# A change to a kernel

A Trainium2 kernel in Tile for eight cores. Each change is traced through the code before it is run; then its result is given, and at the end why.

## The inputs

From the reference program:

~~~python
kernel_name = 'mk_adaln_d1_jaxref_r8_7c14a1'
~~~

The reference program's inputs, by name, type and shape, before any split over the cores:

~~~text
L0_attn_x: bfloat16 [8, 512, 128]
L0_attn_A: bfloat16 [64, 64]
L0_attn_Bw: bfloat16 [64, 128]
L0_attn_Bb: bfloat16 [64]
L0_attn_Cw: bfloat16 [128, 64]
L0_attn_Cb: bfloat16 [128]
L0_attn_Dw: bfloat16 [128, 128]
L0_attn_Db: bfloat16 [128]
L0_attn_W_ih: bfloat16 [384, 128]
L0_attn_b_ih: bfloat16 [384]
L0_attn_W_hh: bfloat16 [384, 128]
L0_attn_b_hh: bfloat16 [384]
L0_attn_proj_w: bfloat16 [128, 128]
L0_attn_proj_b: bfloat16 [128]
L0_attn_gate_w: bfloat16 [2, 128]
L0_attn_gate_b: bfloat16 [2]
L0_ffn_gate_w: bfloat16 [8, 128]
L0_ffn_w1: bfloat16 [8, 128, 512]
L0_ffn_b1: bfloat16 [8, 512]
L0_ffn_w2: bfloat16 [8, 512, 128]
L0_ffn_b2: bfloat16 [8, 128]
L0_c: bfloat16 [8, 128]
L0_wmod: bfloat16 [128, 768]
~~~

## The kernel

This version passes the check below.

~~~python
from contextlib import ExitStack
from concourse import mybir
import concourse.bass as bass
from concourse.masks import make_identity
F32 = mybir.dt.float32
BF = mybir.dt.bfloat16
F16 = mybir.dt.float16
I32 = mybir.dt.int32
AF = mybir.ActivationFunctionType
ALU = mybir.AluOpType
AX = mybir.AxisListType
ET = mybir.EngineType
CORES = ("core_a", "core_b", "hbm")
T = 512
D = 128
NG = 12
WU = 24
C = 8
NJ = 32
TOL_G = 2.0 ** -3.5
TOL_S = 2.0 ** -4
def input_shard_spec():
    return {"L0_attn_x": (CORES, None, None), "L0_c": (CORES, None)}
def kernel(tc, ins, outs):
    nc = tc.nc
    out = outs[0]
    g = lambda n: ins["L0_attn_" + n]
    te, ve, se, gp, sy = nc.tensor, nc.vector, nc.scalar, nc.gpsimd, nc.sync
    with ExitStack() as ctx:
        cp = ctx.enter_context(tc.tile_pool(name="const", bufs=1))
        wk = ctx.enter_context(tc.tile_pool(name="work", bufs=2))
        pp = ctx.enter_context(tc.tile_pool(name="psum", bufs=1, space=bass.MemoryType.PSUM))
        def bank(tag, shape, dt=F32):
            return pp.tile(shape, dt, name=tag, tag=tag)
        def toks(i, off=0):
            lo = off + 256 * (i // 2) + i % 2
            return slice(lo, lo + 255, 2)
        def load(eng, name, shape, src):
            t = cp.tile(shape, BF, name=name)
            dst = t[:].rearrange("p (a b) d -> p a (b d)", b=2) if name == "x" else t[:]
            eng.dma_start(out=dst, in_=src)
            return t
        order = tc.manual_schedule(engines={ET.PE, ET.Activation, ET.DVE, ET.Pool})
        order.__enter__()
        zer = cp.tile([128, 4, 128], F16, name="zer")
        ve.memset(zer[:], 0.0)
        eps = cp.tile([128, 1], F32, name="eps")
        ve.memset(eps[:], 1e-5)
        x = load(sy, "x", [128, 4, D], ins["L0_attn_x"][0].rearrange("(a p b) d -> p a b d", p=128, b=2).rearrange("p a b d -> p a (b d)"))
        wmod = load(gp, "wmod", [128, 768], ins["L0_wmod"][:, :])
        wih = load(se, "wih", [128, 3, D], g("W_ih")[:, :].rearrange("(c p) d -> p c d", p=128))
        ccol = load(sy, "ccol", [128, 1], ins["L0_c"][0].unsqueeze(1))
        se.preload_act_table_set("natural_log_exp_and_others")
        whh = load(se, "whh", [128, 3, D], g("W_hh")[:, :].rearrange("(c p) d -> p c d", p=128))
        bih = load(sy, "bih", [1, 384], g("b_ih")[:].unsqueeze(0))
        bhh = load(sy, "bhh", [1, 384], g("b_hh")[:].unsqueeze(0))
        sBw = load(sy, "sBw", [64, D], g("Bw")[:, :])
        sA = load(sy, "sA", [64, 2, 64], g("A")[:, :].unsqueeze(1).to_broadcast([64, 2, 64]))
        bbr = load(sy, "bbr", [1, 2, 64], g("Bb")[:].unsqueeze(0).unsqueeze(0).to_broadcast([1, 2, 64]))
        idb = cp.tile([128, 128], BF, name="idb")
        make_identity(nc, idb[:])
        sDw = load(sy, "sDw", [128, D], g("Dw")[:, :])
        sPw = load(sy, "sPw", [128, D], g("proj_w")[:, :])
        sCw = load(sy, "sCw", [128, 2, 64], g("Cw")[:, :].unsqueeze(1).to_broadcast([128, 2, 64]))
        sgw = load(sy, "sgw", [2, D], g("gate_w")[:, :])
        cbr = load(sy, "cbr", [1, D], g("Cb")[:].unsqueeze(0))
        dbr = load(sy, "dbr", [1, D], g("Db")[:].unsqueeze(0))
        pbr = load(sy, "pbr", [1, D], g("proj_b")[:].unsqueeze(0))
        gbr = load(sy, "gbr", [1, 2], g("gate_b")[:].unsqueeze(0))
        fgw = load(sy, "fgw", [8, D], ins["L0_ffn_gate_w"][:, :])
        b1r = load(sy, "b1r", [32, D], ins["L0_ffn_b1"][:, :].rearrange("e (c p) -> (e c) p", p=128))
        b2r = load(sy, "b2r", [8, D], ins["L0_ffn_b2"][:, :])
        w2 = load(sy, "w2", [128, 32, D], ins["L0_ffn_w2"][:, :, :].rearrange("e (c p) h -> p (e c) h", p=128))
        w1 = load(sy, "w1", [128, 8, 512], ins["L0_ffn_w1"][:, :, :].rearrange("e h f -> h e f"))
        ones = cp.tile([1, D], BF, name="ones")
        gp.memset(ones[:], 1.0)
        half = cp.tile([1, 1], BF, name="half")
        gp.memset(half[:], 0.5)
        idh = cp.tile([128, 128], F16, name="idh")
        gp.tensor_copy(idh[:], idb[:])
        atb = cp.tile([128, 128], BF, name="atb")
        gp.memset(atb[:], 0.0)
        bxp = cp.tile([128, WU + 256], F16, name="bxp")
        G = [cp.tile([128, T + 2], F16, name=f"G{i}") for i in range(2)]
        for t_ in G:
            gp.memset(t_[:, 0:2], 0.0)
        GL = G[(NG - 1) % 2]
        INJ = cp.tile([128, 4, 4, 128], F16, name="INJ")
        nw = cp.tile([128, 192], F16, name="nw")
        idf = cp.tile([128, 128], F32, name="idf")
        w8 = cp.tile([128, 8], F32, name="w8")
        oneb = cp.tile([128, 1], BF, name="oneb")
        nid = nw[:, 64:192]
        gp.memset(nw[:], 0.0)
        gp.tensor_scalar(nid, idh[:], -1.0, None, ALU.mult)
        gp.tensor_copy(idf[:], idb[:])
        for e in range(8):
            gp.memset(w8[:, e:e + 1], float(8 - e))
        gp.memset(oneb[:], 1.0)
        zt = [[cp.tile([128, 130], F16, name=f"z{j}_{q}") for q in range(2)] for j in range(4)]
        for j in range(4):
            for q in range(2):
                gp.memset(zt[j][q][:, 0:2], 0.0)
        hT = cp.tile([128, T], F16, name="hT")
        wihT = cp.tile([128, 3, D], BF, name="wihT")
        whhT = cp.tile([128, 3, D], BF, name="whhT")
        bwT = cp.tile([128, 64], BF, name="bwT")
        oW = cp.tile([128, 3, D], F16, name="oW")
        cwT, dwT, pwT = oW[:, 0, :], oW[:, 1, :], oW[:, 2, :]
        gwT = cp.tile([128, 2], BF, name="gwT")
        fb_ = cp.tile([128, 40], F32, name="fb_")
        fgT, b1T = fb_[:, 0:8], fb_[:, 8:40]
        modc = cp.tile([128, 4], F32, name="modc")
        bcol = cp.tile([128, 7], F32, name="bcol")
        gab = cp.tile([128, 2, D], F32, name="gab")
        gaB, gbB = gab[:, 0, :], gab[:, 1, :]
        gx = cp.tile([128, 4, 2], F32, name="gx")
        ybr = cp.tile([1, 2, D], F16, name="ybr")
        w2g = cp.tile([128, 32, D], BF, name="w2g")
        b2g = cp.tile([8, D], F16, name="b2g")
        S = cp.tile([128, 256], F16, name="S")
        Sw = cp.tile([128, NJ], F16, name="Sw")
        Shi = cp.tile([128, 256], BF, name="Shi")
        Slo = cp.tile([128, 256], BF, name="Slo")
        st = cp.tile([128, 4, 6], F32, name="st")
        mv = cp.tile([128, 4, 2], F32, name="mv")
        sd = cp.tile([128, 4], F32, name="sd")
        rs = cp.tile([128, 4], F32, name="rs")
        xn = cp.tile([128, 4, D], F16, name="xn")
        csb = cp.tile([128, 128], F16, name="csb")
        cc_ = cp.tile([128, 3], F32, name="cc_")
        def keep_clock(n, tag="X3"):
            warm = bank(tag, [128, 512])
            for _ in range(n):
                te.matmul(warm[:], zer[:, 0, :], zer[:].rearrange("p a b -> p (a b)"), start=True, stop=True)
        keep_clock(5)
        wtp = bank("ZA", [128, 3, D], BF)
        for k in range(3):
            te.transpose(wtp[:, k, :], wih[:, k, :], idb[:])
        wtq = bank("s0", [128, 3, D], BF)
        for k in range(3):
            te.transpose(wtq[:, k, :], whh[:, k, :], idb[:])
        keep_clock(2)
        for i in range(4):
            ve.bn_stats(st[:, i, :], x[:, i, :])
        ve.tensor_scalar(cc_[:, 0:1], ccol[:], -80.0, None, ALU.max)
        for i in range(4):
            ve.bn_aggr(mv[:, i, :], st[:, i, :])
        se.activation(cc_[:, 1:2], cc_[:, 0:1], AF.Exp, scale=-1.0)
        se.activation(sd[:], mv[:, :, 1], AF.Ln, bias=eps[:])
        ve.tensor_copy(wihT[:, 0:2, :], wtp[:, 0:2, :])
        ve.tensor_scalar(cc_[:, 1:2], cc_[:, 1:2], 1.0, None, ALU.add)
        ve.tensor_copy(wihT[:, 2, :], wtp[:, 2, :])
        ve.reciprocal(cc_[:, 2:3], cc_[:, 1:2])
        ve.tensor_scalar(csb[:], ccol[:].to_broadcast([128, 128]), cc_[:, 2:3], None, ALU.mult)
        se.activation(rs[:], sd[:], AF.Exp, scale=-0.5)
        se.preload_act_table_set("silu_and_others")
        mcp = bank("X0", [128, 16])
        for k, j in enumerate((1, 0, 4, 3)):
            if k % 2 == 0:
                te.matmul(mcp[:, k:k + 1], ones[:], ones[:, 0:1], start=True, stop=False)
            te.matmul(mcp[:, k:k + 1], wmod[:, j * D:(j + 1) * D], csb[:, 0:1], start=k % 2 == 1, stop=True)
        mbp = bank("X2", [128, 256])
        te.matmul(mbp[:, 0:128], csb[:], wmod[:, 256:384], start=True, stop=True)
        te.matmul(mbp[:, 128:256], csb[:], wmod[:, 640:768], start=True, stop=True)
        xtp = bank("ZB", [128, T], F16)
        for i in range(4):
            ve.tensor_scalar(xn[:, i, :], x[:, i, :], mv[:, i, 0:1], rs[:, i:i + 1], ALU.subtract, ALU.mult)
            te.transpose(xtp[:, i * D:(i + 1) * D], xn[:, i, :], idh[:])
            if i == 2:
                ve.tensor_copy(modc[:], mcp[:, 0:4])
        mcq = bank("X1", [128, 16])
        one_, hf_ = ones[:, 0:1], half[:, 0:1]
        col = lambda row, q: row[:, q * D:(q + 1) * D]
        for k, (rows, wt) in enumerate((
                ((col(bih, 0), col(bhh, 0)), one_), ((col(bih, 1), col(bhh, 1)), one_), ((col(bih, 2),), one_),
                ((col(bhh, 2),), hf_), ((bbr[:].rearrange("o a b -> o (a b)"),), one_),
                ((col(bih, 0), col(bhh, 0)), hf_), ((col(bih, 1), col(bhh, 1)), hf_))):
            for m, row in enumerate(rows):
                te.matmul(mcq[:, k:k + 1], row, wt, start=m == 0, stop=m == len(rows) - 1)
        se.copy(bcol[:], mcq[:, 0:7])
        se.copy(whhT[:, 0:2, :], wtq[:, 0:2, :])
        stp = bank("s1", [128, 128], BF)
        te.transpose(stp[:, 64:128], sBw[:], idb[0:64, 0:64])
        te.transpose(stp[:, 0:64], sA[:].rearrange("m a k -> m (a k)"), idb[0:64, 0:64])
        keep_clock(1)
        ile = lambda ap: ap.rearrange("d (q p) -> d p q", q=2)
        two = lambda ap: ap.rearrange("d (p q) -> d p q", q=2)
        ve.tensor_scalar(two(hT[:, 0:256]), ile(xtp[:, 0:256]), modc[:, 0:1], modc[:, 1:2], ALU.mult, ALU.add)
        se.activation(two(hT[:, 256:512]), ile(xtp[:, 256:512]), AF.Identity, bias=modc[:, 1:2], scale=modc[:, 0:1])
        ve.tensor_scalar(whhT[:, 2, :], wtq[:, 2, :], 0.5, None, ALU.mult)
        ve.tensor_copy(bwT[:], stp[:, 64:128])
        ve.tensor_copy(atb[0:64, 0:64], stp[0:64, 0:64])
        ve.tensor_copy(atb[64:128, 64:128], stp[64:128, 0:64])
        sg = cp.tile([128, 256], F32, name="sg")
        ab = cp.tile([128, 256], F32, name="ab")
        mbs = cp.tile([128, 256], F32, name="mbs")
        state = [None]
        step_no = [-WU]
        live = {}
        last = []
        def ssm_pe():
            s = step_no[0]
            if s >= C:
                return
            if "ssm" not in live:
                live["ssm"] = bank("s1", [128, 2, NJ])
            p = live["ssm"][:, s % 2, :]
            i0 = WU + s
            te.matmul(p, idh[:], bxp[:, i0:i0 + 8 * (NJ - 1) + 1:8], start=True, stop=state[0] is None)
            if state[0] is not None:
                te.matmul(p, atb[:], state[0], start=False, stop=True)
            live["p"] = p
        def ssm_act():
            s = step_no[0]
            if s >= C:
                return
            step_no[0] += 1
            if s >= 0:
                o = S[:, s:s + 8 * (NJ - 1) + 1:8]
            elif s == -1:
                o = Sw[:]
            else:
                o = wk.tile([128, NJ], F16, name="ss")[:]
            last.append(se.activation(o, live["p"], AF.Silu))
            state[0] = o
        first = cp.tile([128, 2, 4, 128], F16, name="first")
        X = {}
        Z = [bank(z_, [128, 4, 128]) for z_ in ("ZA", "ZB")]
        U = {}
        NU = 4 * NG
        def unit(u):
            if u not in U:
                j = u % 4
                U[u] = {q: wk.tile([128, 128], F16, name=f"{q}{j}")[:] for q in ("tr", "tz", "zc", "pm", "nn")}
                U[u]["z"] = zt[j][(u // 4) % 2]
                if u < 4:
                    U[u]["tr"], U[u]["tz"] = first[:, 0, u, :], first[:, 1, u, :]
            return U[u]
        def zr(u, q):
            return Z[(u + 1 + q) % 2][:, 2 * ((u % 4) // 2) + q, :]
        def pe_inj(u):
            if 4 <= u < NU:
                if u % 4 not in X:
                    X[u % 4] = bank(f"X{u % 4}", [128, 2, 128])
                te.matmul(X[u % 4][:], idh[:], INJ[:, u % 4, 0:2, :], start=True, stop=False, skip_group_check=True)
        def keep_warm(u, n):
            for _ in range(n):
                te.matmul(X[u % 4][:], zer[:, 0, :], zer[:, 0:2, :], start=False, stop=False, skip_group_check=True)
        def pe_w(u):
            if 4 <= u < NU:
                k, j = u // 4, u % 4
                hp = G[(k - 1) % 2][:, 128 * j + 1:128 * j + 129]
                te.matmul(X[j][:, 1, :], whhT[:, 0, :], hp, start=False, stop=False, skip_group_check=True)
                te.matmul(X[j][:, 0, :], whhT[:, 2, :], hp, start=False, stop=True, skip_group_check=True)
        def pe_wz(u):
            if 4 <= u < NU:
                k, j = u // 4, u % 4
                hp = G[(k - 1) % 2][:, 128 * j + 1:128 * j + 129]
                te.matmul(zr(u, 0), idh[:], INJ[:, j, 2, :], start=True, stop=False, skip_group_check=True)
                te.matmul(zr(u, 0), whhT[:, 1, :], hp, start=False, stop=True, skip_group_check=True)
        def act_r(u):
            if 4 <= u < NU:
                j, t_ = u % 4, unit(u)
                se.activation(t_["tr"], X[j][:, 1, :], AF.Tanh, scale=0.5)
        def act_z(u):
            if 4 <= u < NU:
                j, t_ = u % 4, unit(u)
                se.activation(t_["tz"], zr(u, 0), AF.Tanh, scale=0.5)
        def pool_zc(u):
            if 0 <= u < NU:
                gp.tensor_scalar(unit(u)["zc"], unit(u)["tz"], -0.5, 0.5, ALU.mult, ALU.add)
        def pool_zz(u):
            if 0 <= u < NU:
                gp.tensor_scalar(unit(u)["z"][:, 2:130], unit(u)["tz"], 0.5, 0.5, ALU.mult, ALU.add)
        def dve_pm(u):
            if 4 <= u < NU:
                j, t_ = u % 4, unit(u)
                ve.scalar_tensor_tensor(t_["pm"], t_["tr"], 1.0, X[j][:, 0, :], ALU.add, ALU.mult)
            elif u < 4:
                ve.tensor_scalar(unit(u)["pm"], unit(u)["tr"], 1.0, bcol[:, 3:4], ALU.add, ALU.mult)
        def pe_injn(u):
            if 0 <= u < NU:
                te.matmul(zr(u, 1), idh[:], INJ[:, u % 4, 3, :], start=True, stop=False, skip_group_check=True)
        def pe_pm(u):
            if 0 <= u < NU:
                te.matmul(zr(u, 1), idh[:], unit(u)["pm"], start=False, stop=True, skip_group_check=True)
        def act_n(u):
            if 0 <= u < NU:
                last.append(se.activation(unit(u)["nn"], zr(u, 1), AF.Tanh))
        def dve_b(u):
            if 0 <= u:
                t_, lo = unit(u), 128 * (u % 4)
                ve.tensor_tensor(G[(u // 4) % 2][:, lo + 2:lo + 130], t_["zc"], t_["nn"], ALU.mult)
        def dve_scan(u):
            if 0 <= u:
                g_ = G[(u // 4) % 2][:, 128 * (u % 4) + 1:128 * (u % 4) + 130]
                ve.tensor_tensor_scan(g_, unit(u)["z"][:, 1:130], g_, 0.0, ALU.mult, ALU.add)
        flag = cp.tile([1, 1], I32, name="flag")
        def okays():
            ve.tensor_scalar(okb[:], okt[:], 1.0, None, ALU.is_le)
        def decide():
            tot = bank("X1", [1, 1])
            for q in range(3):
                live["tot"] = te.matmul(tot[:], okb[:, q:q + 1], oneb[:], start=q == 0, stop=q == 2)
            last.append(se.copy(flag[:], tot[:]))
        extra = {}
        def later(n, f):
            extra.setdefault(n, []).append(f)
        gt = cp.tile([128, 4, 2], F32, name="gt")
        cpb = cp.tile([1, 2, D], F32, name="cpb")
        def prep(n):
            if n == 2:
                tw = live["tw"] = bank("s0", [128, 512], BF)
                te.transpose(tw[:, 384:386], sgw[:], idb[0:2, 0:2])
                te.transpose(tw[:, 0:128], sCw[:].rearrange("f a s -> f (a s)"), idb[:])
                gp.tensor_scalar(sg[:], mbs[:], 0.0, 2.0, ALU.is_ge, ALU.mult)
            elif n == 3:
                te.transpose(live["tw"][:, 128:256], sDw[:], idb[:])
                te.transpose(live["tw"][:, 256:384], sPw[:], idb[:])
                te.transpose(live["tw"][:, 386:394], fgw[:], idb[0:8, 0:8])
                te.transpose(live["tw"][:, 394:426], b1r[:], idb[0:32, 0:32])
            elif n == 4:
                ve.tensor_copy(gwT[:], live["tw"][:, 384:386])
                gp.tensor_scalar(sg[:], sg[:], -1.0, None, ALU.add)
            elif n == 7:
                gp.tensor_tensor(ab[:], mbs[:], sg[:], ALU.mult)
            elif n == 6:
                ve.tensor_copy(fb_[:], live["tw"][:, 386:426])
            elif n == 9:
                gp.tensor_scalar(ab[:], ab[:], 0.25, None, ALU.max)
            elif n == 12:
                gp.tensor_tensor(gab[:].rearrange("p a d -> p (a d)"), ab[:], sg[:], ALU.mult)
            elif 14 <= n < 17:
                q = n - 14
                ve.tensor_tensor(oW[:, q, :], live["tw"][:, q * D:(q + 1) * D], gaB, ALU.mult)
                if n == 16:
                    gp.tensor_tensor(cpb[:, 0, :], cbr[:], dbr[:], ALU.add)
            elif n == 18:
                p = live["gp"] = bank("s0", [128, 4, 2])
                te.matmul(p[:], ones[:], gbr[:].unsqueeze(1).to_broadcast([1, 4, 2]), start=True, stop=False, skip_group_check=True)
                for i in range(4):
                    te.matmul(p[:, i, :], hT[:, toks(i)], gwT[:], start=False, stop=True, skip_group_check=True)
                gp.tensor_copy(cpb[:, 1, :], pbr[:])
            elif n == 19:
                se.activation(gt[:], live["gp"][:], AF.Tanh, scale=0.5)
            elif n == 20:
                ve.tensor_scalar(gx[:], gt[:], 0.5, 0.5, ALU.mult, ALU.add)
                gp.tensor_tensor(ybr[:, 0, :], cpb[:, 0, :], gab[0:1, 0, :], ALU.mult)
            elif n == 22:
                gp.tensor_tensor(ybr[:, 1, :], cpb[:, 1, :], gab[0:1, 0, :], ALU.mult)
            elif n == 24:
                gp.tensor_tensor(b2g[:], b2r[:], gab[0:8, 1, :], ALU.mult)
            elif n in (26, 28, 30):
                y0_part((n - 26) // 2)
        def after(later_, earlier):
            for e_ in earlier:
                tc.add_manual_dep(later_.ins, e_.ins.name, mybir.DependencyInfo(
                    mybir.DependencyClass.NoSync, mybir.DependencyReason.DATA), reason="table order")
        okt = cp.tile([128, 3], F32, name="okt")
        okb = cp.tile([128, 3], BF, name="okb")
        junk = cp.tile([128, 256], F16, name="junk")
        def seams():
            dsp = bank("s1", [128, NJ])
            te.matmul(dsp[:], idh[:], Sw[:], start=True, stop=False, skip_group_check=True)
            te.matmul(dsp[:, 1:NJ], nid, S[:, 7:8 * (NJ - 1):8], start=False, stop=False, skip_group_check=True)
            te.matmul(dsp[:, 0:1], nw[:, 0:128], S[:, 255:256], start=False, stop=True, skip_group_check=True)
            se.activation(junk[:, 0:NJ], dsp[:], AF.Square, scale=1.0 / TOL_S, accum_out=okt[:, 2:3])
        def change(h):
            a_, b_ = G[(NG - 2) % 2], G[(NG - 1) % 2]
            p = live.setdefault("chg", None) or bank("X0", [128, T])
            live["chg"] = p
            sl = slice(2 + 256 * h, 258 + 256 * h)
            te.matmul(p[:, 256 * h:256 * h + 256], idh[:], a_[:, sl], start=True, stop=False, skip_group_check=True)
            te.matmul(p[:, 256 * h:256 * h + 256], nid, b_[:, sl], start=False, stop=True, skip_group_check=True)
        def measure(h):
            se.activation(junk[:], live["chg"][:, 256 * h:256 * h + 256], AF.Square, scale=1.0 / TOL_G, accum_out=okt[:, h:h + 1])
        x1 = cp.tile([128, 4, D], F32, name="x1")
        t1s = cp.tile([128, 4, D], F32, name="t1s")
        def y0_bias(hf):
            return te.matmul(live["y"][hf][:], ones[:], ybr[:, 0:1, :].to_broadcast([1, 2, D]), start=True, stop=False, skip_group_check=True)
        def y0_tok(i):
            te.matmul(live["y"][i // 2][:, i % 2, :], hT[:, toks(i)], dwT, start=False, stop=False, skip_group_check=True)
        def y0_part(k):
            if k == 0:
                live["y"] = [bank("s0", [128, 2, D])]
                y0_bias(0)
            else:
                y0_tok(k - 1)
        def y1_half(hf, parts):
            if hf == 1:
                live["y"].append(bank("s1", [128, 2, D]))
                y0_bias(1)
                y0_tok(2)
                y0_tok(3)
            rows = slice(64 * hf, 64 * hf + 64)
            for q in range(2):
                for p_ in parts:
                    te.matmul(live["y"][hf][:, q, :], p_[rows, q:256:2], oW[rows, 0, :], start=False, stop=p_ is parts[-1], skip_group_check=True)
        def y1_scale(i):
            ys = wk.tile([128, D], F32, name="ys")
            se.mul(ys[:], live["y"][i // 2][:, i % 2, :], gx[:, i, 0:1])
            live["t1s"] = gp.tensor_tensor(t1s[:, i, :], ys[:], x[:, i, :], ALU.add)
        def idle(n):
            if "idle" not in live:
                live["idle"] = bank("X2", [128, T])
            for _ in range(n):
                te.matmul(live["idle"][:, 0:256], zer[:, 0, :], zer[:, 0:2, :], start=True, stop=True)
        def y2_bias():
            y2 = bank("X3", [128, 4, D])
            b = te.matmul(y2[:], ones[:], ybr[:, 1:2, :].to_broadcast([1, 4, D]), start=True, stop=False, skip_group_check=True)
            after(b, [live["tot"]])
            live["y2b"] = b
            return y2
        def sp():
            if "sp" not in live and step_no[0] < C:
                live["sp"] = True
                ssm_pe()
        def sa():
            if live.pop("sp", None):
                ssm_act()
        gin = {k: bank(b_, [128, 2, 256]) for k, b_ in enumerate(("X1", "X3", "X0"))}
        def gate_in(k, h):
            te.matmul(gin[k][:, h, :], wihT[:, k, :], hT[:, 256 * h:256 * h + 256], start=True, stop=True)
        def first_gate(q, h):
            se.activation(first[:, q, 2 * h:2 * h + 2, :], gin[q][:, h, :].rearrange("p (s t) -> p s t", s=2),
                          AF.Tanh, scale=0.5, bias=bcol[:, 5 + q:6 + q])
        def inj_n(h):
            ve.tensor_scalar(INJ[:, 2 * h:2 * h + 2, 3, :], gin[2][:, h, :].rearrange("p (s t) -> p s t", s=2),
                             bcol[:, 2:3], None, ALU.add)
        def inj_rz(q):
            se.activation(INJ[:, :, 1 + q, :], gin[q][:].rearrange("p h (s t) -> p (h s) t", s=2),
                          AF.Identity, bias=bcol[:, q:q + 1])
        bp = bank("s0", [128, WU + 256])
        gate_in(0, 0)
        gate_in(2, 0)
        gate_in(1, 0)
        first_gate(0, 0)
        inj_n(0)
        gate_in(0, 1)
        gate_in(2, 1)
        gate_in(1, 1)
        dve_pm(0)
        dve_pm(1)
        pe_injn(0)
        pe_injn(1)
        te.matmul(bp[0:64, 0:WU], zer[:, 0, 0:64], zer[:, 0, 0:WU], start=True, stop=True)
        first_gate(1, 0)
        for rows, lo, n_, t0 in ((slice(0, 64), WU, 256, 0), (slice(64, 128), 0, 256 + WU, 256 - WU)):
            te.matmul(bp[rows, lo:lo + n_], bbr[:, 0, :], one_.to_broadcast([1, n_]), start=True, stop=False)
            te.matmul(bp[rows, lo:lo + n_], bwT[:], hT[:, t0:t0 + n_], start=False, stop=True)
        pe_pm(0)
        pe_pm(1)
        keep_clock(1, "s1")
        ve.tensor_scalar(unit(0)["zc"], unit(0)["tz"], -0.5, 0.5, ALU.mult, ALU.add)
        inj_n(1)
        pool_zz(0)
        pool_zc(1)
        pool_zz(1)
        first_gate(0, 1)
        act_n(0)
        act_n(1)
        first_gate(1, 1)
        se.copy(bxp[:], bp[:])
        for n in range(NU):
            if n == NU - 2:
                okays()
            sp()
            sa()
            act_r(n + 3)
            pe_wz(n + 3)
            if n > 0:
                pe_injn(n + 2)
            dve_b(n)
            if n == 0:
                pe_injn(2)
            dve_pm(n + 2)
            pe_pm(n + 2)
            if n >= 2:
                pe_inj(n + 4)
            prep(n)
            dve_scan(n)
            pool_zc(n + 2)
            act_z(n + 3)
            pool_zz(n + 2)
            if n == 0:
                inj_rz(0)
                ve.tensor_scalar(INJ[:, :, 0, :], zer[:], bcol[:, 3:4], None, ALU.add)
            act_n(n + 2)
            if n == 0:
                inj_rz(1)
            if n == 1:
                se.copy(mbs[:], mbp[:])
            if n < 2:
                pe_inj(n + 4)
            if n < 4:
                keep_warm(n + 4, 2)
            pe_w(n + 4)
            if n == NU - 2:
                decide()
            for f in extra.get(n, []):
                f()
            if step_no[0] == C and "sp" not in live:
                step_no[0] += 1
                seams()
                live["end"] = n
            elif "end" in live and n - live["end"] < 8:
                k = n - live["end"]
                if k < 3:
                    y1_half(k - 1, [S])
                elif k >= 4:
                    y1_scale(k - 4)
            if n >= NU - 4:
                idle(2)
            if n == 4 * (NG - 1) - 2:
                change(0)
                measure(0)
            if n == 4 * (NG - 1) - 1:
                change(1)
                measure(1)
        assert step_no[0] > C
        y2 = y2_bias()
        idle(2)
        order.__exit__(None, None, None)
        xn2 = cp.tile([128, 4, D], F32, name="xn2")
        h2f = cp.tile([128, T], F32, name="h2f")
        h2b = cp.tile([128, T], BF, name="h2b")
        selw = cp.tile([128, 4, 8], F32, name="selw")
        sel16 = cp.tile([128, 4, 8], F16, name="sel16")
        acc = cp.tile([128, 4, D], F32, name="acc")
        mine = cp.tile([128, 4, D], BF, name="mine")
        every = [cp.tile([128, 8, 256], BF, name=f"every{q}") for q in range(2)]
        s2 = cp.tile([128, 4, 6], F32, name="s2")
        m2 = cp.tile([128, 4, 2], F32, name="m2")
        d2 = cp.tile([128, 4], F32, name="d2")
        r2 = cp.tile([128, 4], F32, name="r2")
        rot = [0]
        def ubank(shape, dt=F32):
            rot[0] += 1
            return bank(("X0", "X1", "X2", "s0", "s1", "X3")[rot[0] % 6], shape, dt)
        def fuse():
            mark = se.copy(junk[0:1, 0:1], GL[0:1, T + 1:T + 2])
            table = se.preload_act_table_set("natural_log_exp_and_others")
            after(table, [mark])
            for i in range(4):
                te.matmul(y2[:, i, :], GL[:, toks(i, 2)], pwT, start=False, stop=True, skip_group_check=True)
            warm = bank("s1", [128, T])
            for _ in range(6):
                te.matmul(warm[:], zer[:, 0, :], zer[:].rearrange("p a b -> p (a b)"), start=True, stop=True)
            h2p = [bank(z_, [128, 256]) for z_ in ("ZA", "ZB")]
            for hf in range(2):
                hh = slice(2 * hf, 2 * hf + 2)
                for i in (2 * hf, 2 * hf + 1):
                    ve.scalar_tensor_tensor(x1[:, i, :], y2[:, i, :], gx[:, i, 1:2], t1s[:, i, :], ALU.mult, ALU.add)
                for i in (2 * hf, 2 * hf + 1):
                    ve.bn_stats(s2[:, i, :], x1[:, i, :])
                for i in (2 * hf, 2 * hf + 1):
                    ve.bn_aggr(m2[:, i, :], s2[:, i, :])
                ln = se.activation(d2[:, hh], m2[:, hh, 1], AF.Ln, bias=eps[:])
                after(ln, [table])
                se.activation(r2[:, hh], d2[:, hh], AF.Exp, scale=-0.5)
            for hf in range(2):
                for q in range(2):
                    i = 2 * hf + q
                    ve.tensor_scalar(xn2[:, i, :], x1[:, i, :], m2[:, i, 0:1], r2[:, i:i + 1], ALU.subtract, ALU.mult)
                    te.transpose(h2p[hf][:, q * D:(q + 1) * D], xn2[:, i, :], idf[:])
                sl = slice(hf * 256, hf * 256 + 256)
                se.activation(h2b[:, sl], h2p[hf][:], AF.Identity, bias=modc[:, 3:4], scale=modc[:, 2:3])
                se.activation(h2f[:, sl], h2p[hf][:], AF.Identity, bias=modc[:, 3:4], scale=modc[:, 2:3])
        def gating():
            t8 = lambda nm: cp.tile([128, 4, 8], F32, name=nm)
            t1_ = lambda nm: cp.tile([128, 4], F32, name=nm)
            bc = lambda v: v[:].unsqueeze(2).to_broadcast([128, 4, 8])
            lp = ubank([128, 4, 8])
            for i in range(4):
                te.matmul(lp[:, i, :], h2f[:, i * D:(i + 1) * D], fgT, start=True, stop=True)
            mx, sm, ew, em = (t1_(q) for q in ("mx", "sm", "ew", "em"))
            dl, ex, eq, oh = (t8(q) for q in ("dl", "ex", "eq", "oh"))
            ve.tensor_reduce(mx[:], lp[:], AX.X, ALU.max)
            ve.tensor_tensor(dl[:], lp[:], bc(mx), ALU.subtract)
            se.activation(ex[:], dl[:], AF.Exp)
            ve.scalar_tensor_tensor(eq[:], dl[:], 0.0, w8[:].unsqueeze(1).to_broadcast([128, 4, 8]), ALU.is_ge, ALU.mult)
            ve.tensor_reduce(em[:], eq[:], AX.X, ALU.max)
            ve.tensor_tensor(oh[:], eq[:], bc(em), ALU.is_equal)
            ve.tensor_reduce(sm[:], ex[:], AX.X, ALU.add)
            ve.reciprocal(ew[:], sm[:])
            ve.tensor_tensor(selw[:], oh[:], bc(ew), ALU.mult)
            ve.tensor_copy(sel16[:], selw[:])
        swT = cp.tile([8, T], F16, name="swT")
        def bias_2():
            swp = ubank([8, T], F16)
            for i in range(4):
                te.transpose(swp[:, i * D:(i + 1) * D], sel16[:, i, :], idh[:])
            se.copy(swT[:], swp[:])
        def bias_2b():
            b2p = ubank([128, 4, D])
            for i in range(4):
                te.matmul(b2p[:, i, :], swT[:, i * D:(i + 1) * D], b2g[:], start=True, stop=True)
            ve.tensor_tensor(acc[:], b2p[:], acc[:], ALU.add)
        def up(e, i0, ni, on_dve):
            hid = wk.tile([128, 4, D * ni], BF, name=f"hid{ni}", bufs=2)
            for c in range(4):
                u = ubank([128, D * ni])
                te.matmul(u[:], w1[:, e, c * D:(c + 1) * D], h2b[:, i0 * D:(i0 + ni) * D], start=True, stop=True)
                col = b1T[:, 4 * e + c:4 * e + c + 1]
                if c in on_dve:
                    ve.tensor_scalar(hid[:, c, :], u[:], col, 0.0, ALU.add, ALU.max)
                else:
                    se.activation(hid[:, c, :], u[:], AF.Relu, bias=col)
            return e, i0, ni, hid
        flip = [0]
        def down(e, i0, ni, hid):
            flip[0] ^= 1
            o = bank(("ZA", "ZB")[flip[0]], [128, ni, D])
            for q in range(ni):
                for c in range(4):
                    te.matmul(o[:, q, :], hid[:, c, q * D:(q + 1) * D], w2g[:, 4 * e + c, :], start=c == 0, stop=c == 3)
            return e, i0, ni, o
        def add(e, i0, ni, o):
            dst = mine if e == 7 else acc
            src = x1 if e == 0 else acc
            for q in range(ni):
                i = i0 + q
                ve.scalar_tensor_tensor(dst[:, i, :], o[:, q, :], selw[:, i, e:e + 1], src[:, i, :], ALU.mult, ALU.add)
        def send(hf):
            with tc.collective(replica_groups=[list(range(8))], shared_outs=[every[hf][:]], sems=1) as cc:
                (recv,) = cc.sems
                cc.remote_dma_broadcast_einops(every[hf][:], mine[:, 2 * hf:2 * hf + 2, :].rearrange("p n d -> p (n d)"),
                                               remote_sem=recv, repeat="R p f -> S p R f")
                cc.wait_inc(recv, 16, acquire=[every[hf][:]])
            sy.dma_start(out=out[:, hf * 256:hf * 256 + 256, :].rearrange("r (p n) d -> p r (n d)", p=128),
                         in_=every[hf][:])
        fr = nc.values_load(flag[0:1, 0:1], min_val=0, max_val=384)
        with tc.If(fr < 384):
            fb = cp
            bxf = fb.tile([64, T], F32, name="bxf")
            pb = bank("s0", [64, T])
            te.matmul(pb[:], bwT[:], hT[:], start=True, stop=True)
            ve.tensor_scalar(bxf[:], pb[:], bcol[0:64, 4:5], None, ALU.add)
            atf = fb.tile([64, 64], F32, name="atf")
            ve.tensor_copy(atf[:], atb[0:64, 0:64])
            wf = fb.tile([128, 3, D], F32, name="wf")
            ve.tensor_copy(wf[:], whhT[:])
            IC = fb.tile([128, 4, T], F16, name="IC")
            for q in range(4):
                ve.tensor_copy(IC[:, q, :].rearrange("p (s t) -> p s t", s=4), INJ[:, :, q, :])
            hs = fb.tile([64, 1], F32, name="hs")
            ve.memset(hs[:], 0.0)
            hr = fb.tile([128, 1], F32, name="hr")
            ve.memset(hr[:], 0.0)
            Sf = fb.tile([64, T], F32, name="Sf")
            with tc.For_i(0, T) as t:
                at = bass.ds(t, 1)
                cin = fb.tile([128, 4], F32, name="cin")
                ve.tensor_copy(cin[:], IC[:, :, at].rearrange("p a o -> p (a o)"))
                bx1 = fb.tile([64, 1], F32, name="bx1")
                ve.tensor_copy(bx1[:], bxf[:, at])
                pu = bank("s1", [64, 1])
                te.matmul(pu[:], atf[:], hs[:], start=True, stop=True)
                pg = bank("ZA", [128, 4])
                for k in range(3):
                    te.matmul(pg[:, k:k + 1], wf[:, k, :], hr[:], start=True, stop=True)
                se.activation(hs[:], pu[:], AF.Silu, bias=bx1[:])
                ve.tensor_copy(Sf[:, at], hs[:])
                pre = fb.tile([128, 3], F32, name="pre")
                ve.tensor_tensor(pre[:, 0:1], pg[:, 0:1], cin[:, 1:2], ALU.add)
                ve.tensor_tensor(pre[:, 1:2], pg[:, 1:2], cin[:, 2:3], ALU.add)
                ve.tensor_tensor(pre[:, 2:3], pg[:, 2:3], cin[:, 0:1], ALU.add)
                tg = fb.tile([128, 2], F32, name="tg")
                se.activation(tg[:], pre[:, 0:2], AF.Tanh, scale=0.5)
                nv = fb.tile([128, 1], F32, name="nv")
                ve.scalar_tensor_tensor(nv[:], tg[:, 0:1], 1.0, pre[:, 2:3], ALU.add, ALU.mult)
                nt = fb.tile([128, 1], F32, name="nt")
                se.activation(nt[:], nv[:], AF.Tanh, bias=cin[:, 3:4])
                zz = fb.tile([128, 1], F32, name="zz")
                ve.tensor_scalar(zz[:], tg[:, 1:2], 0.5, 0.5, ALU.mult, ALU.add)
                df = fb.tile([128, 1], F32, name="df")
                ve.tensor_tensor(df[:], hr[:], nt[:], ALU.subtract)
                ve.scalar_tensor_tensor(hr[:], df[:], zz[:], nt[:], ALU.mult, ALU.add)
                ve.tensor_copy(GL[:, bass.ds(t + 2, 1)], hr[:])
            fhi = fb.tile([64, T], BF, name="fhi")
            ve.tensor_copy(fhi[:], Sf[:])
            flo = fb.tile([64, T], BF, name="flo")
            ve.tensor_tensor(flo[:], Sf[:], fhi[:], ALU.subtract)
            for o, i_ in ((Shi, fhi), (Slo, flo)):
                ve.tensor_copy(o[0:64, :], i_[:, 0:256])
                sy.dma_start(out=o[64:128, :], in_=i_[:, 256:512])
            live["y"] = [bank("s0", [128, 2, D])]
            y0_bias(0)
            y0_tok(0)
            y0_tok(1)
            for hf in range(2):
                y1_half(hf, [Shi, Slo])
            for i in range(4):
                y1_scale(i)
        order = tc.manual_schedule(engines={ET.PE, ET.Activation, ET.DVE, ET.Pool})
        order.__enter__()
        fuse()
        for e in range(8):
            after(gp.tensor_tensor(w2g[:, 4 * e:4 * e + 4, :], w2[:, 4 * e:4 * e + 4, :],
                                   gbB.unsqueeze(1).to_broadcast([128, 4, D]), ALU.mult), [live["t1s"]])
        steps = [(0, 0, 2, (0, 1)), (0, 2, 2, (1,))] + [(e, 0, 4, (2,)) for e in range(1, 6)] + [
            (6, 0, 2, (2,)), (7, 0, 2, (1, 3)), (6, 2, 2, (2,)), (7, 2, 2, (1, 3))]
        hids, outs_ = [], []
        for k, st_ in enumerate(steps):
            hids.append(up(*st_))
            if k == 0:
                gating()
            if k >= 1:
                outs_.append(down(*hids[k - 1]))
                if k == 2:
                    bias_2()
                if k == 3:
                    bias_2b()
                add(*outs_[k - 1])
                if steps[k - 1][:2] == (7, 0):
                    order.__exit__(None, None, None)
                    send(0)
                    order = tc.manual_schedule(engines={ET.PE, ET.Activation, ET.DVE, ET.Pool})
                    order.__enter__()
        add(*down(*hids[-1]))
        order.__exit__(None, None, None)
        send(1)
~~~

## The check

Each version is built for the chip and then run in the instruction-level simulator with its race detector on. The run must end, and the outputs must be finite and agree with the reference within bounds. A version can fail by a data race, a semaphore race, a deadlock, NaN or inf, wrong values, a read of memory that it has not written, or a refusal by the build. The simulator fills memory that was never written with NaN and refuses most reads of bytes that still belong to an earlier tile. Tile gives a tile its slot at its first write; tiles of one tag take their slots in the order in which the code first writes them, while other ready work may be reordered; a deadlock over slots is found when the kernel is built.

## Change 1, to the kernel above

~~~diff
--- before.py
+++ after.py
@@ -14,7 +14,7 @@
 T = 512
 D = 128
 NG = 12
-WU = 24
+WU = 56
 C = 8
 NJ = 32
 TOL_G = 2.0 ** -3.5
@@ -465,16 +465,22 @@
         for n in range(NU):
             if n == NU - 2:
                 okays()
-            sp()
-            sa()
+            odd = n % 2 == 1
+            if not odd:
+                sp()
+                sa()
             act_r(n + 3)
             pe_wz(n + 3)
             if n > 0:
                 pe_injn(n + 2)
+            if odd:
+                sp()
             dve_b(n)
             if n == 0:
                 pe_injn(2)
             dve_pm(n + 2)
+            if odd:
+                sa()
             pe_pm(n + 2)
             if n >= 2:
                 pe_inj(n + 4)
@@ -486,6 +492,9 @@
             if n == 0:
                 inj_rz(0)
                 ve.tensor_scalar(INJ[:, :, 0, :], zer[:], bcol[:, 3:4], None, ALU.add)
+            if not odd:
+                sp()
+                sa()
             act_n(n + 2)
             if n == 0:
                 inj_rz(1)
~~~

### Trace

1. The diff, hunk by hunk.
   - `WU = 24` becomes 56. This widens `bxp` to [128, 312] F16 and `bp` (tag s0) to [128, 312] F32. It changes the zero matmul's width, `t0 = 256 - WU`, the start value `step_no = [-WU]` and the index `i0 = WU + s`.
   - At the loop's top, `sp()`/`sa()` run only for even n.
   - For odd n, `sp()` goes before `dve_b(n)` and `sa()` after `dve_pm(n + 2)`.
   - For even n, a second `sp()`/`sa()` pair stands before `act_n(n + 2)`. These touch tag s1 (`live["ssm"]`), the `ss` slots, `S`, `Sw`, and the trip at which `live["end"]` is set.

2. Do the wider shapes fit? `bp` holds 312*4 = 1248 bytes per partition, under one 2 KiB bank, and a matmul of N = 312 is below 512. `bxp` grows by 64 bytes per partition. For the upper rows t0 = 256-56 = 200, so the read is `hT[:, 200:512]`, which ends exactly at T. The lower rows write columns 56..311 and read `hT[:, 0:256]`. The zero matmul writes columns 0..55 of partitions 0-63, so `se.copy(bxp[:], bp[:])` finds every column written.

3. Can the later `start=True` matmul of the lower rows destroy the zeros? The Trainium skill's PSUM page says that first_mm clears bits over the bank and quadrants, not data. The zeros in columns 0..55 remain, and no later matmul accumulates there in those quadrants. Closed.

4. Does the strided read of `bxp` stay inside? `i0` runs from 56-56 = 0 to 56+7 = 63. The slice `i0:i0 + 8 * (NJ - 1) + 1:8` ends at 63+249 = 312, with last element 311. It is in bounds and has 32 columns.

5. Can two recurrence steps in one trip break the state chain? In trip n = 0, `sp` for s = -56 writes half 0 of `live["ssm"]` with the start matmul only, since `state[0]` is None. `sa` writes an `ss` slot and sets `state[0]`. The second `sp`, s = -55, writes half 1, adds `atb` times the state, and the second `sa` writes the other slot. Then s = -54 uses half 0 again. The start clears bits of the whole bank's quadrants, but the other half's group has already stopped and its data is not altered. Each PE step needs the previous Silu's result, so the reuse of halves and of the two `ss` slots follows the data chain. Tile supplies the waits.

6. Does the split in odd trips lose or double a step? `sp()` sets `live["sp"]` and `live["p"]`; `dve_b` and `dve_pm` touch neither; `sa()` pops the key and calls `ssm_act`, which increments `step_no`. One step per odd trip, and the key is clear by the trip's end. PE order at n = 1 is `pe_injn(3)`, the ssm matmuls, `pe_pm(3)`: the groups are in different banks (Z tags against s1), so no start flag disturbs the other. Closed.

7. When does the recurrence end? It needs 56 + 8 = 64 steps. An even trip makes two, an odd trip one, hence three per pair.
   - After n = 0: 2 steps, `step_no` = -54. After n = 1: 3 steps, -53.
   - After n = 21 (11 pairs): 33 steps, `step_no` = -23.
   - After n = 41 (21 pairs): 63 steps, `step_no` = 7.
   - At n = 42 the first pair makes step 64 with s = 7, and `step_no` = 8 = C. The second `sp()` fails `step_no[0] < C`, and its `sa()` pops None.

   So `seams()` runs at n = 42, `step_no` becomes 9, and `live["end"] = 42`. In the earlier code 32 steps ended at n = 31.

8. Are the checks ready for `okays()`? `seams` writes `okt[:, 2:3]` in trip 42. `change`/`measure` run at n = 4*11-2 = 42 and n = 43. `okays()` is at n = 46, so all three columns of `okt` are written first. `assert step_no[0] > C` sees 9 > 8 and is quiet. Bank s1 passes from `live["ssm"]` to `dsp` to the second half of `live["y"]` in code order, so no slot cycle shows.

9. Is the tail after `live["end"]` completed? The branch is `elif "end" in live and n - live["end"] < 8`, with `y1_half(k - 1, [S])` for k < 3 and `y1_scale(k - 4)` for k >= 4.
   - n = 43: k = 1, `y1_half(0)`.
   - n = 44: k = 2, `y1_half(1)`.
   - n = 45: k = 3, nothing.
   - n = 46: k = 4, `y1_scale(0)`.
   - n = 47: k = 5, `y1_scale(1)`.

   The loop is `range(NU)` with NU = 48, so n = 48 and 49 do not exist. `y1_scale(2)` and `y1_scale(3)` are never issued there. Earlier, end = 31 placed k = 7 at n = 38.

10. Who else writes `t1s[:, 2, :]` and `t1s[:, 3, :]`? `y1_scale` is the only writer: `gp.tensor_tensor(t1s[:, i, :], ...)`. Its other call is inside `with tc.If(fr < 384)`, which redoes all four i. That branch runs only when a check fails. When all 3*128 checks hold, `flag` is 384 and it is skipped. A longer warm-up gives the seam check less to fail on, and the G checks are not altered, so the skip is expected, though the input values are not printed.

11. What reads them? `fuse()` does `ve.scalar_tensor_tensor(x1[:, i, :], y2[:, i, :], gx[:, i, 1:2], t1s[:, i, :], ALU.mult, ALU.add)` for all i. For i = 2 and 3 the third operand was never written. `t1s` has its own slot in a bufs=1 pool under its own name, so the bytes are the simulator's NaN fill and not another tile's data. `x1`, then `bn_stats`, `r2`, `h2b`, the logits, `acc` and the second half of `out` all become NaN. `after(..., [live["t1s"]])` finds a recorded instruction, so the build has no complaint there.

12. Weighing: shapes, banks and the recurrence hold. The missing two scale steps are fixed at build time and meet the reader on every schedule in which the fallback is skipped. The forecast is that the kernel builds, and the unwritten half of `t1s` shows as NaN on the way to the output. The nearest alternative is the same fault reported as a read of unwritten memory. A pass would need the fallback to run.

Verdict before the run: it produces NaN or inf (chance of passing: 4 in 100).

### Result

The version read memory that it had not written, or went out of bounds.

~~~text
concourse.bass_interp.WorkerFailure: Worker process crashed during simulation: 1 (exit code 1), 2 (exit code 1), 3 (exit code 1), 4 (exit code 1), 5 (exit code 1), 6 (exit code 1), 7 (exit code 1), 8 (exit code 1)
Worker 1 raised RuntimeError: Attempt to read data for sbuf tensor t1s_325 (id: 88) accessed memory that's uninitialized
(The other workers' errors are in this exception's `raised`, and on stderr.)
~~~

## Trying a fix

Steps 9 to 11 found this fault. `t1s_325` is the tile `t1s`, in the message of worker 1; with `live["end"]` = 42, k reaches only 5 at n = 47, so slices 2 and 3 stay unwritten. A repair must issue `y1_scale` for k = 6 and 7 before `fuse()`.

~~~diff
--- before.py
+++ after.py
@@ -529,4 +529,6 @@
                 measure(1)
         assert step_no[0] > C
+        for k in range(NU - live["end"], 8):
+            y1_scale(k - 4)
         y2 = y2_bias()
         idle(2)
~~~

The added loop runs for k = 6 and 7 and writes `t1s[:, 2, :]` and `t1s[:, 3, :]` from bank s1, which nothing takes over until the fallback or `fuse()`. `gx` was written at n = 20, and both halves of `live["y"]` are complete after n = 44. The `ys` slots rotate as before, and no space is added. The remaining risk is a second fault in the doubled recurrence steps, which steps 4 to 8 make unlikely. Chance of passing: 92 in 100.

The patched version passed the check.

The passing run confirms that issuing `y1_scale(2)` and `y1_scale(3)` after the loop cures the fault, and that the doubled recurrence steps hid no second one in the simulator; the patched version was not run on a chip. The longer warm-up stays whole. The two calls lose their place between the gate steps of the trips. The `elif` branch, with more than one call per trip, is another place to mend.

## Why change 1 failed

The rule is the check's own: a version can fail by a read of memory that it has not written. Before the change only spare trips protected the tail: with its last call at n = 38, nine trips were left of `range(NU)`, and no line asserted that it had ended. `assert step_no[0] > C` tests the recurrence alone.

On a chip whose checks hold, `x1` would take leftover bytes for two token groups, so its results would be wrong (not run).

The trace in hindsight. The cause was right, but the outcome forecast was not. Steps 7, 9 and 10 decided the cause, and their counts hold on recounting.

Step 12 is false: "the unwritten half of `t1s` shows as NaN on the way to the output". The simulator refused the read of `t1s` itself, as "uninitialized". Step 11's "all become NaN" is false for the same reason: the run stopped at the read. Step 12 had named the true report, "a read of unwritten memory", only as the alternative.

The failing run settles step 10's doubt, which rested on inputs not printed: had the fallback run, it would have written all four slices. The patched version's pass bears out steps 2 to 8 as far as the simulator tests them.

To carry over. When a change lengthens a recurrence spread over a fixed unrolled loop, count the trip on which it ends and check that every follow-up call keyed to that trip is still issued before its result is read, inside the loop or after it; in the simulator an unwritten part of a tile can be reported at its first read.
